# A change to a kernel

A Trainium2 kernel in raw Bass. Each change is traced through the code before it is run; then its result is given, and at the end why.

## The inputs

From the reference program:

~~~python
kernel_name = 'mk_adaln_d1_jaxref_r8_b6ec93'
~~~

The reference program's inputs, by name, type and shape:

~~~text
L0_attn_x: float32 [1, 2048, 128]
L0_attn_Wq: float32 [128, 1024]
L0_attn_bq: float32 [1024]
L0_attn_Wk: float32 [128, 256]
L0_attn_bk: float32 [256]
L0_attn_Wv: float32 [128, 256]
L0_attn_bv: float32 [256]
L0_attn_Wo: float32 [1024, 128]
L0_attn_bo: float32 [128]
L0_ffn_gate: float32 [128, 8]
L0_ffn_experts_w1: float32 [8, 128, 512]
L0_ffn_experts_w2: float32 [8, 512, 128]
L0_ffn_experts_w3: float32 [8, 128, 512]
L0_c: float32 [1, 128]
L0_wmod: float32 [128, 768]
~~~

## The kernel

This version passes the check below. Parts that the changes do not touch are left out, as marked.

~~~python
from contextlib import ExitStack
import numpy as np
import concourse.bass as bass
from concourse import mybir
ALU = mybir.AluOpType
ACT = mybir.ActivationFunctionType
AX = mybir.AxisListType
F32 = mybir.dt.float32
F32R = mybir.dt.float32r
BF16 = mybir.dt.bfloat16
P = 128
BANK = 512
HEAD = 64
# ... lines 14 to 23 left out
def constants(tokens):
    cos, sin = rotary_tables(tokens)
    row, col = np.arange(P)[:, None], np.arange(P)[None, :]
# ... lines 27 to 33 left out
def block_kernel(nc, x_in, Wq, bq, Wk, bk, Wv, bv, Wo, bo, gate, w1, w2, w3, c, wmod,
                 cos, sin, ident_in, causal_in, out):
    T, E = x_in.shape[1], x_in.shape[2]
    GROUPS = Wk.shape[1] // HEAD
    QH = Wq.shape[1] // HEAD // GROUPS
    PAIRS = QH // 2
    TILES = T // P
    QK = (QH + 1) * HEAD
    QKV = QK + HEAD
    NX, INNER = w1.shape[0], w1.shape[2]
    IT = INNER // P
    TB = BANK // P
    SCORE_BANKS, RING_BANKS = 2, 4
    CHUNKS = TILES // TB
# ... lines 48 to 50 left out
    N_J = CHUNKS * PAIRS
    def weight(x):
        if x[0] in ("s", "max"):
            _, J, m, t, b = x if x[0] == "max" else (x[0], x[1], x[4], x[3], x[2])
            part = 1.0 if b < J % N_J // PAIRS else ((t + 1) if x[0] == "max" else (TB - t)) / TB
# ... lines 56 to 70 left out
    def tail_steps(J):
        steps = [("sum", J, m, piece) for m in range(2) for piece in range(3)]
        steps += [("rowsum", J), ("norm", J)]
        return steps + ([("out", J // PAIRS)] if J % PAIRS == PAIRS - 1 else [])
    def diag_steps(J):
        if J // PAIRS == CHUNKS - 1:
            return [("diagsum", J, m, part) for m in range(2) for part in range(2)]
        return [("poolsum", J, m, J // PAIRS) for m in range(2)]
    main = []
    starts, pending = [], []
    for J in PAIR_STEPS:
        starts.append(len(main))
        for q in range(J // PAIRS + 1):
            for r in range(TB):
# ... lines 85 to 90 left out
                pending = [("pv", J, q, r)]
    starts.append(len(main))
    before = np.cumsum([0.0] + [weight(x) for x in main])
    begin = [float(before[k]) for k in starts]
    begin.append(begin[-1] + 30.0)
    def place(items, lo, hi):
        at = [begin[int(x)] + (x % 1) * (begin[int(x) + 1] - begin[int(x)]) for x in (lo, hi)]
        ends = np.cumsum([weight(x) for x in items])
        return [(at[0] + (at[1] - at[0]) * float(end - weight(x) / 2) / float(ends[-1]), x)
                for x, end in zip(items, ends)]
    def merge(*placed):
        return [x for _, x in sorted((y for items in placed for y in items), key=lambda y: y[0])]
    end = N_J
    side = [
        place(maxima(2, 0), 0.05, 0.99),
        place([("qmax", 2, 0)] + maxima(2, 1), 1.01, 1.74),
        place(parts(2), 0.6, 2.59), place(turned(2), 2.59, 3.05), place(parts(3), 3.23, 4.08),
# ... lines 108 to 126 stand in the diff
        i = TILES + k
        lead_in += [("proj", i)] * (k < 2 * TB) + [("low", i - 1)] * (0 < k <= 2 * TB) + [("qk", i - 2)] * (k > 1)
        if k % 2 and k // 2 in range(1, 4):
            lead_in.append(("modulation", k // 2 - 1))
        if k > TB + 1:
# ... lines 132 to 137 stand in the diff
            self.at = {}
            number = {}
            for x in order:
                self.at[x] = number.setdefault(x[0], 0)
                number[x[0]] += 1
            self.number = number
            self.slot_at, self.engine_of = {}, []
            for x in order:
                for key, engine in {
                    "proj": [(x, "dve")], "qk": [(("q",) + x[1:], "act"), (("k",) + x[1:], "act")],
                    "max": [(x, "dve")], "qmax": [(x, "act")], "rowsum": [(x, "dve")],
                    "out": [(x, "dve")],
                }.get(x[0], []):
# ... lines 151 to 174 stand in the diff
        def sem(name):
            return ctx.enter_context(nc.semaphore(name))
        PS = ctx.enter_context(nc.psum_tensor("PS", [P, 8, BANK], F32))
        SCORES, RING, AV = 0, 2, 6
        ident = sb("ident", [P, P])
        ident16 = sb("ident16", [P, P], BF16)
# ... lines 181 to 189 stand in the diff
        modcol = sb("modcol", [P, 4])
        gates = sb("gates", [P, 2, E])
        XA = sb("XA", [P, TILES, E])
        hT = sb("hT", [P, TILES, P])
# ... lines 194 to 201 left out
        k_split = sb("k_split", [P, TB, 2, P], F32R)
        q_max = sb("q_max", [P, 2, TB, QH, P], F32R)
# ... lines 204 to 211 stand in the diff
        inv_rows = sb("inv_rows", [P, BANK])
        attnT = sb("attnT", [P, PAIRS, BANK])
        full = sb("full", [P, QUADS, TB, BANK])
        diag = sb("diag", [P, 2, TB, BANK])
        X = full[:, 0].rearrange("p a b -> p (a b)").rearrange("p (i e) -> p i e", e=E)
        normed = [full[:, n].rearrange("p a b -> p (a b)").rearrange("p (i e) -> p i e", e=E)
                  for n in (3, 0)]
        wmod_sb = full[:, 1].rearrange("p a b -> p (a b)")[:, 0:6 * E]
        causal = full[:, 2, 0, 0:2 * P].rearrange("p (a b) -> p a b", b=P)
        silu_c, bo_sb, gate_bo = (full[:, 2, 1, n * P:(n + 1) * P] for n in range(3))
# ... lines 222 to 229 left out
        hT_hi, hT_lo = KT[:, 0, :], KT[:, 1, :]
# ... lines 231 to 234 left out
        logits, rank, tok_w = (full[:, 5, 3, n * TILES * NX:(n + 1) * TILES * NX]
# ... lines 236 to 241 left out
        dve_chain, silu_c_ready, mod_filled, mod_ready = (
            sem("dve_chain"), sem("silu_c_ready"), sem("mod_filled"), sem("mod_ready"))
        var_ready, std_ready, norm_ready = sem("var_ready"), sem("std_ready"), sem("norm_ready")
        norm_transposed, hT_ready = sem("norm_transposed"), sem("hT_ready")
        q_scaled, masks_ready, modcol_ready = sem("q_scaled"), sem("masks_ready"), sem("modcol_ready")
        proj_added, pool_chain, rotated_ready, pool_added = (
            sem("proj_added"), sem("pool_chain"), sem("rotated_ready"), sem("pool_added"))
        ring_filled, ring_act, ring_dve, vector_chain = (
            sem("ring_filled"), sem("ring_act"), sem("ring_dve"), sem("vector_chain"))
        max_ready, scores_ready, probs_ready, pv_done = (
# ... lines 252 to 259 stand in the diff
        w2_ready, w13_ready = sem("w2_ready"), sem("w13_ready")
        hT_rounded, hT_split, w_rounded = sem("hT_rounded"), sem("hT_split"), sem("w_rounded")
        gu_filled, silu_ready, hidden_ready = sem("gu_filled"), sem("silu_ready"), sem("hidden_ready")
        y_filled, y_added = sem("y_filled"), sem("y_added")
# ... lines 264 to 285 stand in the diff
        UNITS = CHUNKS * IT
        @block.sync
        def _(sp):
            sp.dma_start(X[:], x_in[0].rearrange("(i p) e -> p i e", p=P)).then_inc(ld_x, 16)
            sp.dma_start(wmod_sb[:], wmod).then_inc(ld_mod, 16)
            sp.dma_start(c_sb[:], c.rearrange("a e -> e a")).then_inc(ld_mod, 16)
# ... lines 292 to 298 stand in the diff
                sp.dma_start(w1_sb[:, b, :], w1[bass.ds(e, 1)].rearrange("o h i -> h (o i)")).then_inc(ld_w[b], 16)
# ... lines 300 to 318 stand in the diff
                e0 = turn * 2
                for b in range(2):
                    sp.wait_ge(y_filled, (e0 + b + 1) * CHUNKS)
                    load_expert(e0 + 2 + b, b)
            for ch in range(CHUNKS):
                sp.wait_ge(y_added, (NX - 1) * TILES + (ch + 1) * TB)
                sp.dma_start(out[0].rearrange("(i p) e -> p i e", p=P)[:, ch * TB:(ch + 1) * TB],
                             XA[:, ch * TB:(ch + 1) * TB]).then_inc(stored, 16)
            sp.wait_ge(stored, CHUNKS * 16)
        @block.gpsimd
        def _(pool):
            chain = [0]
            def link(ins):
# ... lines 332 to 358 stand in the diff
                            pool.wait_ge(pv_done, n.at["pv", J, q, TB - 1] + 1)
                            a, b = quad_of[J, m, q] % QUADS, quad_of[J, m, q - 1] % QUADS
                            nc.gpsimd.tensor_tensor(full[:, a], full[:, a], full[:, b], ALU.add)\
                              .then_inc(pool_added, 1)
                            continue
                        pool.wait_ge(probs_ready, n.at["s", J, ch, TB - 1, m] + 1)
                        acc = full[:, acc_quad(J, m)]
                        if ch:
                            pool.wait_ge(pv_done, n.at["pv", J, ch - 1, TB - 1] + 1)
                            for r in range(TB):
                                last = nc.gpsimd.tensor_tensor(acc[:, r, r * P:BANK], acc[:, r, r * P:BANK],
                                                               diag[:, m, r, r * P:BANK], ALU.add)
                        else:
                            for r in range(0, TB, 2):
# ... lines 373 to 381 stand in the diff
                    pool.wait_ge(low_ready, n.at[x] - 1)
                    pool.wait_ge(q_max_ready, n.at[x] - 1)
                qk = qkv_sb[:, i % 2, :].rearrange("p (h n) -> p h n", n=HEAD)
                rc = rot_cos[:].rearrange("p (h n) -> p h n", n=HEAD)
                rs = rot_sin[:].rearrange("p (h n) -> p h n", n=HEAD)
                ro = rotated[:, i % 2].rearrange("p (h n) -> p h n", n=HEAD)
                halves = 2 * (QH + 1)
                link(nc.gpsimd.tensor_tensor(rot_cos[:].rearrange("p (h n) -> p h n", n=HALF),
                                             qkv_sb[:, i % 2, :].rearrange("p (h n) -> p h n", n=HALF),
                                             cos_sb[:, i:i + 1, :].broadcast_to([P, halves, HALF]), ALU.mult))
                for lo, hi in ((0, HALF), (HALF, HEAD)):
                    sn = sin_sb[:, i:i + 1, lo:hi].broadcast_to([P, QH + 1, HALF])
                    done = link(nc.gpsimd.tensor_tensor(rs[:, :, lo:hi], qk[:, :, HALF - lo:HEAD - lo], sn, ALU.mult))
                pool.wait_ge(pool_chain, done)
                done = link(nc.gpsimd.tensor_tensor(ro, rc, rs, ALU.add))
# ... lines 397 to 405 stand in the diff
            def split_w(b, e):
                for parts, w in ((w1_parts, w1_sb), (w3_parts, w3_sb)):
# ... lines 408 to 433 left out
        def _(act):
            for w, b, at in ((Wq, bq, slice(0, QH * HEAD)), (Wk, bk, slice(QH * HEAD, QK)), (Wv, bv, slice(QK, QKV))):
                act.dma_start(wqkv[:, 0:GROUPS, at], w.rearrange("e (g n) -> e g n", g=GROUPS)).then_inc(ld_attn, 16)
                act.dma_start(bqkv[:, 0:GROUPS, at], b.rearrange("(g n) -> g n", g=GROUPS).partition_broadcast(P))\
                   .then_inc(ld_attn, 16)
            act.dma_start(cos_sb[:], cos.rearrange("(i p) d -> p i d", p=P)).then_inc(ld_attn, 16)
# ... lines 440 to 480 stand in the diff
                                act.wait_ge(pool_added, n.at["poolsum", oJ, om, oq + 1] + 1)
                            else:
                                act.wait_ge(quad_added, n.at["quadsum", oJ, om, TB - 1] // TB + 1)
                    act.wait_ge(scores_ready, n.at[x] + 1)
# ... lines 485 to 499 stand in the diff
                    act.wait_ge(ring_filled, n.slot_at["k", x[1] - TB] + 1)
                q = rotated[:, b % 2, 0:QH * HEAD].rearrange("p (h n) -> p h n", n=HEAD)
                k = rotated[:, b % 2, QH * HEAD:QK].unsqueeze(1).broadcast_to([P, 2, HEAD])
# ... lines 503 to 529 stand in the diff
            nc.scalar.activation(tok_w[:], logits[:], ACT.Exp).then_inc(exp_logits, 1)
            with act.Fori(0, NX // 2) as turn:
                e0 = turn * 2
                for u in range(2 * UNITS):
                    act.wait_ge(gu_filled, e0 * UNITS + u + 1)
                    nc.scalar.activation(silu_g[:, u % 2, :], PS[:, 2 * (u % 2), :], ACT.Silu).then_inc(silu_ready, 1)
        @block.vector
        def _(dve):
            chain = [0]
            def link(ins):
                chain[0] += 1
                ins.then_inc(dve_chain, 1)
                dve.wait_ge(dve_chain, chain[0])
            def tile_stats(source, tiles):
                for i in tiles:
                    last = nc.vector.bn_stats(stats[:, i, :], source[:, i, :])
                link(last)
# ... lines 547 to 560 stand in the diff
                    last.then_inc(norm_ready, 1)
            def modulation(part):
                if part == 0:
# ... lines 564 to 572 left out
                    nc.vector.memset(PS[:, AV + 1, :], 0.0)
                    link(nc.vector.tensor_tensor(gate_bo[:], gates[:, 0, :], bo_sb[:], ALU.mult))
# ... lines 575 to 581 stand in the diff
            dve.wait_ge(ld_x, 16)
            tile_stats(X, range(TILES))
# ... lines 584 to 586 left out
            nc.vector.tensor_scalar(modcol[:, 1:4:2], PS[:, 5, 1:4:2], 1.0, None, ALU.add).then_inc(modcol_ready, 1)
# ... lines 588 to 597 left out
            vlinks = [0]
            def vlink(ins):
# ... lines 600 to 606 stand in the diff
                kind = x[0]
# ... lines 608 to 623 stand in the diff
                    dve.wait_ge(parts_ready, n.at[x] + 1)
                    nc.vector.tensor_tensor(q_split[:, b, :, 1, :],
                                            rotated[:, b % 2, 0:QH * HEAD].rearrange("p (h n) -> p h n", n=HEAD),
                                            q_split[:, b, :, 0, :].bitcast(F32), ALU.subtract)
                    nc.vector.tensor_tensor(k_split[:, b, 1, 0:HEAD], rotated[:, b % 2, QH * HEAD:QK],
                                            k_split[:, b, 0, 0:HEAD].bitcast(F32), ALU.subtract).then_inc(low_ready, 1)
                elif kind == "max":
                    _, J, m, t, b = x
                    ch = J % N_J // PAIRS
                    bank = ring_wait(x)
                    width = BANK if b < ch else (t + 1) * P
# ... lines 635 to 647 left out
                elif kind == "quadsum":
                    _, J, m, k = x
                    q = CHUNKS - 2
                    if k == 0:
                        dve.wait_ge(pv_done, n.at["pv", J, q, TB - 1] + 1)
                        dve.wait_ge(pool_added, n.at["poolsum", J, m, q - 1] + 1)
                    a, b = quad_of[J, m, q] % QUADS, quad_of[J, m, q - 1] % QUADS
                    last = nc.vector.tensor_tensor(full[:, a, k], full[:, a, k], full[:, b, k], ALU.add)
                    if k == TB - 1:
# ... lines 657 to 663 stand in the diff
                        dve.wait_ge(quad_added, n.at["quadsum", J, m, TB - 1] // TB + 1)
                    for r in ((0, 3), (1, 2))[part]:
                        last = nc.vector.tensor_tensor(acc[:, r, r * P:BANK], acc[:, r, r * P:BANK],
                                                       diag[:, m, r, r * P:BANK], ALU.add)
                    if part == 1:
# ... lines 669 to 677 stand in the diff
                            dve.wait_ge(diag_added, n.at["diagsum", J, m, 1] // 2 + 1)
                    if ch == 0:
                        if piece == 2:
                            nc.vector.tensor_tensor(acc[:, 0, 2 * P:BANK], acc[:, 0, 2 * P:BANK],
                                                    acc[:, 1, 2 * P:BANK], ALU.add).then_inc(sum_ready, 1)
                    elif piece < 2:
                        ins = nc.vector.tensor_tensor(acc[:, piece], acc[:, piece], acc[:, piece + 2], ALU.add)
                        if piece == 1:
                            vlink(ins)
                    else:
                        nc.vector.tensor_tensor(acc[:, 0], acc[:, 0], acc[:, 1], ALU.add).then_inc(sum_ready, 1)
                elif kind == "rowsum":
                    J = x[1]
                    bank = ring_wait(x)
                    nc.vector.transpose(sum_cols[:], PS[:, bank, :]).then_inc(ring_dve, 1)
                    dve.wait_ge(ring_dve, n.emptied(x)[1])
                    vlink(nc.vector.reciprocal(inv_cols[:], sum_cols[:, 0:BANK:32]))
                    vlink(nc.vector.transpose(inv_rows[:].rearrange("p (a b) -> p a b", b=32),
# ... lines 696 to 703 stand in the diff
                    bank = ring_wait(x)
                    ch = x[1]
                    i = ch % CHUNKS * TB
# ... lines 707 to 735 stand in the diff
                                        logits[:, :, 0:j + 1], ALU.is_gt)
                if j + 1 < NX:
# ... lines 738 to 779 left out
            turn_of(NX - 2, True)
        @block.tensor
# ... lines 782 to 803 stand in the diff
            pe.wait_ge(masks_ready, 1)
            known = {}
            def need(s, value):
# ... lines 807 to 813 stand in the diff
                        engine = n.engine_of[k - RING_BANKS]
                        need(ring_sem[engine], n.engine_of[:k - RING_BANKS + 1].count(engine))
                    return RING + k % RING_BANKS
                def taken(key):
                    if key in n.slot_at:
                        engine, count = n.emptied(key)
                        need(ring_sem[engine], count)
# ... lines 821 to 828 stand in the diff
                    bank = ring_bank(("q", i))
                    for h in range(QH):
# ... lines 831 to 833 left out
                    last.then_inc(ring_filled, 1)
                    bank = ring_bank(("k", i))
# ... lines 836 to 839 left out
                elif kind == "max":
# ... lines 841 to 843 left out
                    bank = ring_bank(x)
# ... lines 845 to 852 left out
                elif kind == "qmax":
# ... lines 854 to 857 left out
                    bank = ring_bank(x)
                    for t in range(TB):
                        last = nc.tensor.transpose(PS[:, bank, t * P:(t + 1) * P],
                                                   q_max[:, J // PAIRS % 2, t, 2 * (J % PAIRS) + m, :].bitcast(F32),
                                                   ident[:])
# ... lines 863 to 870 stand in the diff
                    kt = q * TB + r
                    q0 = r * P if q == ch else 0
                    bank = SCORES + k % SCORE_BANKS
# ... lines 874 to 879 left out
                        last = nc.tensor.matmul(PS[:, bank, q0:q0 + P], ident16[:], causal16[:, 1, :],
                                                start=False, stop=True)
# ... lines 882 to 897 stand in the diff
                    J = x[1]
                    need(sum_ready, 2 * n.at[x] + 2)
                    bank = ring_bank(x)
# ... lines 901 to 904 left out
                    last.then_inc(ring_filled, 1)
                elif kind == "out":
                    ch = x[1]
                    need(attn_ready, n.at["norm", PAIRS * ch + PAIRS - 1] + 1)
                    bank = ring_bank(x)
# ... lines 910 to 939 stand in the diff
            def gate_up(e0, u, first=False):
                b, it, ch = u // UNITS, u % IT, u % UNITS // IT
# ... lines 942 to 997 left out
    for i, (shape, dtype) in enumerate(_OUTS):
# ... lines 999 to 1003 left out
~~~

## The check

Each version is built for the chip and then run in the instruction-level simulator with its race detector on. The run must end, and the outputs must be finite and agree with the reference within bounds. A version can fail by a data race, a semaphore race, a deadlock, NaN or inf, wrong values, a read of memory that it has not written, or a refusal by the build. The simulator fills memory that was never written with NaN and refuses most reads of bytes that still belong to an earlier tile.

## Change 1, to the kernel above

~~~diff
--- before.py
+++ after.py
@@ -108,19 +108,24 @@
         place(turned(3), 3.84, 4.87),
         place(max_steps(3), 2.01, 2.95), place(max_steps(4), 2.82, 3.88), place(max_steps(5), 4.02, 4.88),
         place(max_steps(6), 4.89, 5.72), place(max_steps(7), 5.77, 6.8),
+        place(diag_steps(5), 6.05, 6.1), place(tail_steps(5), 6.22, 6.84),
+        place(diag_steps(6) + tail_steps(6), 7.0, 7.48),
+        place(diag_steps(7), 8.01, 8.38),
+    ] + [place([("qmax", J, 1)], J - 0.03, J - 0.02) for J in range(2, N_J)]\
+      + [place(diag_steps(J), J + 1.02, J + 1.1) for J in range(5)]\
+      + [place(tail_steps(J), J + 1.36, J + 2.02) for J in range(5)]
+    next_group = [
         place(parts(CHUNKS), 6.19, 7.16), place(turned(CHUNKS), 7.32, 7.47), place(max_steps(end), 7.4, 7.71),
         place(parts(CHUNKS + 1), 7.42, 8.14), place(maxima(end + 1, 0) + maxima(end + 1, 1), 7.77, 7.85),
         place([("qmax", end, 1)], 7.71, 7.79),
         place(turned(CHUNKS + 1), 8.0, 8.36), place([("qmax", end + 1, m) for m in range(2)], 8.4, 8.7),
-        place(diag_steps(5), 6.05, 6.1), place(tail_steps(5), 6.22, 6.84),
-        place(diag_steps(6) + tail_steps(6), 7.0, 7.48),
-        place(tail_steps(-1), 0.02, 1.1), place(diag_steps(7), 8.01, 8.38),
-    ] + [place([("qmax", J, 1)], J - 0.03, J - 0.02) for J in range(2, N_J)]\
-      + [place(diag_steps(J), J + 1.02, J + 1.1) for J in range(5)]\
-      + [place(tail_steps(J), J + 1.36, J + 2.02) for J in range(5)]
-    closing = tail_steps(-1)
-    body = [("values",)] + merge([(float(b), x) for b, x in zip(before, main)], [(begin[end], x) for x in pending],
-                                 *side)
+    ]
+    def group_order(*more):
+        return merge([(float(b), x) for b, x in zip(before, main)], [(begin[end], x) for x in pending],
+                               *side, *more)
+    def of_group(order, g):
+        per_group = {"proj": TILES, "low": TILES, "qk": TILES, "out": CHUNKS}
+        return [x if x[0] == "modulation" else (x[0], x[1] + g * per_group.get(x[0], N_J)) + x[2:] for x in order]
     lead_in = []
     maxima_first = max_steps(end) + [("qmax", end, 1)] + max_steps(end + 1) + [("qmax", end + 1, 1)]
     for k in range(2 * TB + 2):
@@ -132,6 +137,11 @@
             n = len(maxima_first) // TB if k < 2 * TB + 1 else len(maxima_first)
             lead_in += maxima_first[:n]
             maxima_first = maxima_first[n:]
+    last_tail = place(tail_steps(-1), 0.02, 1.1)
+    steps = of_group(lead_in, -1)
+    for g in range(GROUPS):
+        steps += of_group(group_order(*([last_tail] if g else []),
+                                      *(next_group if g < GROUPS - 1 else [place(tail_steps(end - 1), 8.4, 8.9)])), g)
     class Counts:
         def __init__(self, order):
             self.order = order
@@ -151,24 +161,24 @@
                     self.slot_at[key] = len(self.engine_of)
                     self.engine_of.append(engine)
             self.vector_links = sum((x[0] == "maxed" and x[1] % N_J >= PAIRS)
-                                    + (x[0] == "sum" and x[1] not in range(PAIRS) and x[3] == 1)
+                                    + (x[0] == "sum" and x[1] % N_J not in range(PAIRS) and x[3] == 1)
                                     + 2 * (x[0] == "rowsum")
                                     for x in order)
         def emptied(self, key):
             n = self.slot_at[key]
             return self.engine_of[n], self.engine_of[:n + 1].count(self.engine_of[n])
+    def local(J):
+        return J % N_J // PAIRS
     QUADS = 7
     quad_of, quad_owner = {}, []
-    for x in body:
+    for x in steps:
         if x[0] == "s" and x[3] == 0:
             _, J, q, _, m = x
-            if q < J // PAIRS or q == 0:
+            if q < local(J) or q == 0:
                 quad_of[J, m, q] = len(quad_owner)
                 quad_owner.append((J, m, q))
     def acc_quad(J, m):
-        J = J % N_J
-        return quad_of[J, m, max(J // PAIRS - 1, 0)] % QUADS
-    assert len(quad_owner) % QUADS == 0
+        return quad_of[J, m, max(local(J) - 1, 0)] % QUADS
     with ExitStack() as ctx:
         def sb(name, shape, dt=F32):
             return ctx.enter_context(nc.sbuf_tensor(name, shape, dt))
@@ -181,9 +191,9 @@
         causal16 = sb("causal16", [P, 2, P], BF16)
         cos_sb = sb("cos_sb", [P, TILES, HALF])
         sin_sb = sb("sin_sb", [P, TILES, HEAD])
-        wqkv = sb("wqkv", [P, GROUPS + 1, QKV])
-        bqkv = sb("bqkv", [P, GROUPS + 1, QKV])
-        wo_sb = sb("wo_sb", [P, 1 + GROUPS, PAIRS, E])
+        wqkv = sb("wqkv", [P, GROUPS, QKV])
+        bqkv = sb("bqkv", [P, GROUPS, QKV])
+        wo_sb = sb("wo_sb", [P, GROUPS, PAIRS, E])
         c_sb = sb("c_sb", [P, 1])
         ones = sb("ones", [P, HEAD])
         gate_sb = sb("gate_sb", [P, NX])
@@ -204,8 +214,10 @@
         QT = sb("QT", [P, 2, QH, BANK], F32R)
         QMT = sb("QMT", [P, QH, BANK], F32R)
         KT = sb("KT", [P, 2, T], F32R)
-        V = sb("V", [P, TILES, HEAD])
-        V_next = sb("V_next", [P, 2 * TB, HEAD])
+        V = sb("V", [P, TILES + 2 * TB, HEAD])
+        def values(i):
+            g, t = divmod(i, TILES)
+            return t + TILES if t < 2 * TB and g % 2 else t
         part_max = sb("part_max", [P, TB, CHUNKS])
         sum_cols = sb("sum_cols", [P, BANK])
         inv_cols = sb("inv_cols", [P, BANK // 32])
@@ -252,8 +264,7 @@
             sem("max_ready"), sem("scores_ready"), sem("probs_ready"), sem("pv_done"))
         diag_added, sum_ready, attn_ready = sem("diag_added"), sem("sum_ready"), sem("attn_ready")
         quad_added = sem("quad_added")
-        engine_through, group_go, pads_ready, values_ready = (
-            sem("engine_through"), sem("group_go"), sem("pads_ready"), sem("values_ready"))
+        pads_ready = sem("pads_ready")
         parts_ready, low_ready, q_max_ready = sem("parts_ready"), sem("low_ready"), sem("q_max_ready")
         router_filled, logits_ready, exp_logits = sem("router_filled"), sem("logits_ready"), sem("exp_logits")
         ld_w = [sem("ld_w0"), sem("ld_w1")]
@@ -264,22 +275,11 @@
         stored = sem("stored")
         block = ctx.enter_context(nc.Block())
         POOL_OPS = 4
-        def loop_sems(n):
-            k = n.number
-            return [
-                (proj_added, k.get("proj", 0)), (pool_chain, POOL_OPS * k.get("proj", 0)),
-                (rotated_ready, k.get("proj", 0)), (pool_added, k.get("poolsum", 0)),
-                (diag_added, k.get("diagsum", 0) // 2),
-                (quad_added, k.get("quadsum", 0) // TB),
-                (ring_filled, len(n.engine_of)), (ring_act, n.engine_of.count("act")),
-                (ring_dve, n.engine_of.count("dve")), (vector_chain, n.vector_links),
-                (max_ready, k.get("maxed", 0)), (scores_ready, k.get("s", 0)), (probs_ready, k.get("s", 0)),
-                (pv_done, k.get("pv", 0)), (sum_ready, k.get("sum", 0) // 3),
-                (attn_ready, k.get("norm", 0)), (values_ready, k.get("values", 0)),
-                (parts_ready, k.get("low", 0)), (low_ready, k.get("low", 0)), (q_max_ready, k.get("low", 0)),
-            ]
         ring_sem = {"act": ring_act, "dve": ring_dve}
-        lead, loop, last_out = Counts(lead_in), Counts(body), Counts(closing)
+        n = Counts(steps)
+        out_bank = RING + n.slot_at["out", GROUPS * CHUNKS - 1] % RING_BANKS
+        ROUTER = RING + (out_bank - RING + 1) % RING_BANKS
+        NORM_BANKS = (SCORES, SCORES + 1, AV, AV + 1)
         NORM_PASSES = [(0, range(CHUNKS)), (1, range(CHUNKS - 1)), (1, range(CHUNKS - 1, CHUNKS))]
         def tiles_of(chunks):
             return slice(chunks[0] * TB, (chunks[-1] + 1) * TB)
@@ -292,7 +292,7 @@
             sp.dma_start(ident[:], ident_in).then_inc(ld_const, 16)
             sp.dma_start(causal[:], causal_in).then_inc(ld_const, 16)
             sp.dma_start(bo_sb[:], bo.partition_broadcast(P)).then_inc(ld_const, 16)
-            sp.dma_start(wo_sb[:, 1:1 + GROUPS], Wo.rearrange("(g j p) e -> p g j e", p=P, j=PAIRS))\
+            sp.dma_start(wo_sb[:], Wo.rearrange("(g j p) e -> p g j e", p=P, j=PAIRS))\
               .then_inc(ld_const, 16)
             sp.dma_start(gate_sb[:], gate).then_inc(ld_const, 16)
             def load_expert(e, b):
@@ -300,19 +300,8 @@
                 sp.dma_start(w3_sb[:, b, :], w3[bass.ds(e, 1)].rearrange("o h i -> h (o i)")).then_inc(ld_w[b], 16)
                 sp.dma_start(w2_sb[:, b, :, :], w2[bass.ds(e, 1)].rearrange("o (t p) h -> p (o t) h", p=P))\
                   .then_inc(ld_w[b], 16)
-            def end_walk(n):
-                for s, count in loop_sems(n):
-                    if count:
-                        sp.wait_ge(s, count)
-                sp.wait_ge(engine_through, 4)
-                for s, count in loop_sems(n):
-                    if count:
-                        sp.sem_clear(s)
-                sp.sem_clear(engine_through)
-                sp.sem_inc(group_go, 1)
-            end_walk(lead)
-            with sp.Fori(0, GROUPS) as g:
-                end_walk(loop)
+            sp.wait_ge(pv_done, n.number["pv"])
+            sp.wait_ge(sum_ready, n.number["sum"] // 3)
             for b in range(2):
                 load_expert(b, b)
             with sp.Fori(0, NX // 2 - 1) as turn:
@@ -332,27 +321,20 @@
                 chain[0] += 1
                 ins.then_inc(pool_chain, 1)
                 return chain[0]
-            nc.gpsimd.memset(wqkv[:, GROUPS, :], 0.0)
-            nc.gpsimd.memset(bqkv[:, GROUPS, :], 0.0)
-            nc.gpsimd.memset(wo_sb[:, 0], 0.0)
-            nc.gpsimd.memset(ones[:], 1.0)
             nc.gpsimd.memset(k_split[:, :, 1, HEAD:HEAD + 1].bitcast(F32), 1.0)
             nc.gpsimd.memset(k_split[:, :, 1, HEAD + 1:P].bitcast(F32), 0.0)
             nc.gpsimd.memset(q_max[:, :, :, :, HEAD + 1:P].bitcast(F32), 0.0)
             for r in range(1, TB):
                 nc.gpsimd.memset(diag[:, :, r, 0:r * P], 0.0)
-            for m in range(2):
-                nc.gpsimd.memset(full[:, acc_quad(-1, m)], 1.0)
-            nc.gpsimd.memset(attnT[:], 0.0).then_inc(pads_ready, 1)
+            nc.gpsimd.memset(ones[:], 1.0).then_inc(pads_ready, 1)
             pool.wait_ge(ld_attn, 128)
-            def walk(n, ends):
-                chain[0] = 0
+            def walk():
                 for x in n.order:
                     if x[0] == "proj":
-                        rotary(n, x)
+                        rotary(x)
                     elif x[0] == "poolsum":
                         _, J, m, q = x
-                        ch = J // PAIRS
+                        ch = local(J)
                         if q > 1:
                             pool.wait_ge(pool_added, n.at["poolsum", J, m, q - 1] + 1)
                         if q < ch:
@@ -373,9 +355,7 @@
                                 last = nc.gpsimd.tensor_tensor(acc[:, r // 2, r * P:BANK], diag[:, m, r, r * P:BANK],
                                                                diag[:, m, r + 1, r * P:BANK], ALU.add)
                         last.then_inc(pool_added, 1)
-                pool.sem_inc(engine_through, 1)
-                pool.wait_ge(group_go, ends)
-            def rotary(n, x):
+            def rotary(x):
                 i = x[1] % TILES
                 pool.wait_ge(proj_added, n.at[x] + 1)
                 if n.at[x] >= 2:
@@ -397,9 +377,7 @@
                 assert chain[0] == POOL_OPS * (n.at[x] + 1)
                 pool.wait_ge(pool_chain, done)
                 pool.sem_inc(rotated_ready, 1)
-            walk(lead, 1)
-            with pool.Fori(0, GROUPS) as g:
-                walk(loop, g + 2)
+            walk()
             def gate_w2(b):
                 nc.gpsimd.tensor_tensor(w2_gated[:, b], w2_sb[:, b],
                                         gates[:, 1:2, :].broadcast_to([P, IT, E]), ALU.mult).then_inc(w2_ready, 1)
@@ -440,41 +418,39 @@
             act.dma_start(sin_sb[:], sin.rearrange("(i p) d -> p i d", p=P)).then_inc(ld_attn, 16)
             act.wait_ge(ld_mod, 32)
             nc.scalar.activation(silu_c[:], c_sb[:, 0:1].broadcast_to([P, P]), ACT.Silu).then_inc(silu_c_ready, 1)
-            def norm(n):
-                k, chunks = NORM_PASSES[n]
-                act.wait_ge(var_ready, n + 1)
+            def norm(part):
+                k, chunks = NORM_PASSES[part]
+                act.wait_ge(var_ready, part + 1)
                 nc.scalar.activation(rstd[:, tiles_of(chunks)], moments[:, tiles_of(chunks), 1], ACT.Sqrt)\
                   .then_inc(std_ready, 1)
                 if k == 0:
                     act.wait_ge(modcol_ready, 1)
                 for r in chunks:
                     act.wait_ge(norm_transposed, k * CHUNKS + r + 1)
-                    nc.scalar.activation(hT[:, r * TB:(r + 1) * TB, :].rearrange("p a b -> p (a b)"), PS[:, r, :],
+                    nc.scalar.activation(hT[:, r * TB:(r + 1) * TB, :].rearrange("p a b -> p (a b)"), PS[:, NORM_BANKS[r], :],
                                          ACT.Identity, bias=modcol[:, 2 * k:2 * k + 1],
                                          scale=modcol[:, 2 * k + 1:2 * k + 2]).then_inc(hT_ready, 1)
                     if k == 1:
-                        nc.scalar.activation(hT_hi[:, r * BANK:(r + 1) * BANK], PS[:, r, :],
+                        nc.scalar.activation(hT_hi[:, r * BANK:(r + 1) * BANK], PS[:, NORM_BANKS[r], :],
                                              ACT.Identity, bias=modcol[:, 2:3], scale=modcol[:, 3:4])\
                           .then_inc(hT_rounded, 1)
             norm(0)
-            def ring_to(n, dst, key, width, shape=None):
+            def ring_to(dst, key, width, shape=None):
                 slot = n.slot_at[key]
                 act.wait_ge(ring_filled, slot + 1)
                 src = PS[:, RING + slot % RING_BANKS, 0:width]
                 if shape:
                     src = src.rearrange("p (a b) -> p a b", a=shape)
                 nc.scalar.activation(dst, src, ACT.Copy).then_inc(ring_act, 1)
-            def exps(n, x):
+            def exps(x):
                 _, J, q, r, m = x
-                ch = J // PAIRS
+                ch = local(J)
                 bank = SCORES + n.at[x] % SCORE_BANKS
                 if q < ch:
                     k = quad_of[J, m, q]
-                    if r == 0 and k in (QUADS - 2, QUADS - 1):
-                        act.wait_ge(ring_filled, n.slot_at["rowsum", -1] + 1)
                     if r == 0 and k >= QUADS:
                         oJ, om, oq = quad_owner[k - QUADS]
-                        if oq >= oJ // PAIRS - 1:
+                        if oq >= local(oJ) - 1:
                             act.wait_ge(ring_filled, n.slot_at["rowsum", oJ] + 1)
                         else:
                             if ("poolsum", oJ, om, oq + 1) in n.at:
@@ -485,15 +461,15 @@
                     nc.scalar.activation(full[:, k % QUADS, r, :], PS[:, bank, :], ACT.Exp).then_inc(probs_ready, 1)
                 else:
                     if r == 0 and J > 0:
-                        act.wait_ge(pv_done, n.at["pv", J - 1, (J - 1) // PAIRS, TB - 1] + 1)
-                        if ("poolsum", J - 1, m, (J - 1) // PAIRS) in n.at:
-                            act.wait_ge(pool_added, n.at["poolsum", J - 1, m, (J - 1) // PAIRS] + 1)
+                        act.wait_ge(pv_done, n.at["pv", J - 1, local(J - 1), TB - 1] + 1)
+                        if ("poolsum", J - 1, m, local(J - 1)) in n.at:
+                            act.wait_ge(pool_added, n.at["poolsum", J - 1, m, local(J - 1)] + 1)
                         else:
                             act.wait_ge(diag_added, n.at["diagsum", J - 1, m, 1] // 2 + 1)
                     act.wait_ge(scores_ready, n.at[x] + 1)
                     nc.scalar.activation(diag[:, m, r, r * P:BANK], PS[:, bank, r * P:BANK], ACT.Exp)\
                       .then_inc(probs_ready, 1)
-            def round_parts(n, x):
+            def round_parts(x):
                 b, ch = x[1] % TB, x[1] // TB
                 act.wait_ge(rotated_ready, n.at[x] + 1)
                 if ("k", x[1] - TB) in n.slot_at:
@@ -503,27 +479,21 @@
                 nc.scalar.copy(q_split[:, b, :, 0, :], q)
                 nc.scalar.copy(k_split[:, b, 0, :].rearrange("p (a n) -> p a n", a=2), k).then_inc(parts_ready, 1)
                 nc.scalar.copy(q_max[:, ch % 2, b, :, 0:HEAD], q).then_inc(q_max_ready, 1)
-            def walk(n, ends):
+            def walk():
                 for x in n.order:
                     if x[0] == "low":
-                        round_parts(n, x)
+                        round_parts(x)
                     elif x[0] == "qk":
                         i = x[1] % TILES
                         ch, t = divmod(i, TB)
-                        ring_to(n, QT[:, ch % 2, :, t * P:(t + 1) * P], ("q",) + x[1:], QH * P, QH)
-                        ring_to(n, KT[:, :, i * P:(i + 1) * P], ("k",) + x[1:], 2 * P, 2)
+                        ring_to(QT[:, ch % 2, :, t * P:(t + 1) * P], ("q",) + x[1:], QH * P, QH)
+                        ring_to(KT[:, :, i * P:(i + 1) * P], ("k",) + x[1:], 2 * P, 2)
                     elif x[0] == "qmax":
-                        ring_to(n, QMT[:, 2 * (x[1] % PAIRS) + x[2], :], x, BANK)
+                        ring_to(QMT[:, 2 * (x[1] % PAIRS) + x[2], :], x, BANK)
                     elif x[0] == "s":
-                        exps(n, x)
-                    elif x[0] == "values":
-                        nc.scalar.copy(V[:, 0:2 * TB, :], V_next[:]).then_inc(values_ready, 1)
-                act.sem_inc(engine_through, 1)
-                act.wait_ge(group_go, ends)
+                        exps(x)
             act.wait_ge(pads_ready, 1)
-            walk(lead, 1)
-            with act.Fori(0, GROUPS) as g:
-                walk(loop, g + 2)
+            walk()
             norm(1)
             norm(2)
             act.wait_ge(logits_ready, 1)
@@ -547,14 +517,14 @@
                 for i in tiles:
                     last = nc.vector.bn_aggr(moments[:, i, :], stats[:, i, :])
                 link(last)
-            def norm_scale(n):
-                t = tiles_of(NORM_PASSES[n][1])
+            def norm_scale(part):
+                t = tiles_of(NORM_PASSES[part][1])
                 nc.vector.tensor_scalar(moments[:, t, 1], moments[:, t, 1], LN_EPS, None, ALU.add)\
                   .then_inc(var_ready, 1)
-                dve.wait_ge(std_ready, n + 1)
+                dve.wait_ge(std_ready, part + 1)
                 link(nc.vector.reciprocal(rstd[:, t], rstd[:, t]))
-            def normalise(source, to, n):
-                for r in NORM_PASSES[n][1]:
+            def normalise(source, to, part):
+                for r in NORM_PASSES[part][1]:
                     for i in range(r * TB, (r + 1) * TB):
                         last = nc.vector.tensor_scalar(to[:, i, :], source[:, i, :], moments[:, i, 0:1],
                                                        rstd[:, i:i + 1], ALU.subtract, ALU.mult)
@@ -575,7 +545,7 @@
                 elif part == 1:
                     nc.vector.tensor_tensor(XA[:], X[:], gate_bo[:].unsqueeze(1).broadcast_to([P, TILES, E]), ALU.add)
                 else:
-                    for g in range(1, 1 + GROUPS):
+                    for g in range(GROUPS):
                         last = nc.vector.tensor_tensor(wo_sb[:, g], wo_sb[:, g],
                                                        gates[:, 0:1, :].broadcast_to([P, PAIRS, E]), ALU.mult)
                     last.then_inc(mod_ready, 1)
@@ -600,7 +570,7 @@
                 vlinks[0] += 1
                 ins.then_inc(vector_chain, 1)
                 dve.wait_ge(vector_chain, vlinks[0])
-            def step(n, x, g):
+            def step(x):
                 def ring_wait(key):
                     dve.wait_ge(ring_filled, n.slot_at[key] + 1)
                     return RING + n.slot_at[key] % RING_BANKS
@@ -608,16 +578,14 @@
                 if kind == "modulation":
                     modulation(x[1])
                 elif kind == "proj":
-                    i = x[1]
+                    g, i = divmod(x[1], TILES)
                     bank = ring_wait(x)
                     if n.at[x] >= 2:
                         dve.wait_ge(rotated_ready, n.at[x] - 1)
                     nc.vector.tensor_tensor(qkv_sb[:, i % 2, :], PS[:, bank, 0:QK],
-                                            bqkv[:, bass.ds(g, 1), 0:QK].rearrange("p o n -> p (o n)"), ALU.add)\
+                                            bqkv[:, g, 0:QK], ALU.add)\
                       .then_inc(proj_added, 1)
-                    v = V[:, i, :] if i < TILES else V_next[:, i - TILES, :]
-                    nc.vector.tensor_tensor(v, PS[:, bank, QK:QKV],
-                                            bqkv[:, bass.ds(g, 1), QK:QKV].rearrange("p o n -> p (o n)"), ALU.add)\
+                    nc.vector.tensor_tensor(V[:, values(x[1]), :], PS[:, bank, QK:QKV], bqkv[:, g, QK:QKV], ALU.add)\
                       .then_inc(ring_dve, 1)
                 elif kind == "low":
                     b = x[1] % TB
@@ -657,7 +625,7 @@
                         last.then_inc(quad_added, 1)
                 elif kind == "diagsum":
                     _, J, m, part = x
-                    ch = J // PAIRS
+                    ch = local(J)
                     acc = full[:, acc_quad(J, m)]
                     if part == 0:
                         dve.wait_ge(probs_ready, n.at["s", J, ch, TB - 1, m] + 1)
@@ -669,9 +637,9 @@
                         last.then_inc(diag_added, 1)
                 elif kind == "sum":
                     _, J, m, piece = x
-                    ch = J // PAIRS
+                    ch = local(J)
                     acc = full[:, acc_quad(J, m)]
-                    if piece == 0 and J >= 0:
+                    if piece == 0:
                         if ("poolsum", J, m, ch) in n.at:
                             dve.wait_ge(pool_added, n.at["poolsum", J, m, ch] + 1)
                         else:
@@ -696,8 +664,7 @@
                                               inv_cols[:].unsqueeze(2).broadcast_to([P, BANK // 32, 32])))
                 elif kind == "norm":
                     J = x[1]
-                    if J >= 0:
-                        dve.wait_ge(pv_done, n.at["pv", J, J // PAIRS, TB - 1] + 1)
+                    dve.wait_ge(pv_done, n.at["pv", J, local(J), TB - 1] + 1)
                     nc.vector.tensor_tensor(attnT[:, J % PAIRS, :], PS[:, AV + J % 2, :], inv_rows[:], ALU.mult)\
                       .then_inc(attn_ready, 1)
                 elif kind == "out":
@@ -707,29 +674,19 @@
                     rows = XA[:, i:i + TB, :].rearrange("p a b -> p (a b)")
                     nc.vector.tensor_tensor(rows, rows, PS[:, bank, :], ALU.add).then_inc(ring_dve, 1)
             dve.wait_ge(pads_ready, 1)
-            def walk(n, g, ends):
-                vlinks[0] = 0
-                for x in n.order:
-                    step(n, x, g + 1 if x[0] == "proj" and x[1] >= TILES else g)
-                dve.sem_inc(engine_through, 1)
-                dve.wait_ge(group_go, ends)
-            walk(lead, -1, 1)
-            with dve.Fori(0, GROUPS) as g:
-                walk(loop, g, g + 2)
-            vlinks[0] = 0
-            for x in last_out.order:
-                if x[0] == "rowsum":
+            for x in n.order:
+                if x == ("rowsum", GROUPS * N_J - 1):
                     tile_stats(XA, range(TILES - TB))
                     norm_scale(1)
-                elif x[0] == "out":
+                elif x == ("out", GROUPS * CHUNKS - 1):
                     normalise(XA, normed[1], 1)
-                step(last_out, x, GROUPS)
-            dve.wait_ge(ring_dve, last_out.emptied(("out", -1))[1])
+                step(x)
+            dve.wait_ge(ring_dve, n.emptied(("out", GROUPS * CHUNKS - 1))[1])
             tile_stats(XA, range(TILES - TB, TILES))
             norm_scale(2)
             normalise(XA, normed[1], 2)
             dve.wait_ge(router_filled, 1)
-            link(nc.vector.tensor_copy(logits[:], PS[:, 5, 0:TILES * NX].rearrange("p (t x) -> p t x", x=NX)))
+            link(nc.vector.tensor_copy(logits[:], PS[:, ROUTER, 0:TILES * NX].rearrange("p (t x) -> p t x", x=NX)))
             for j in range(NX):
                 of_j = logits[:, :, j:j + 1]
                 nc.vector.tensor_tensor(beats[:, :, 0:j + 1, j], of_j.broadcast_to([P, TILES, j + 1]),
@@ -782,22 +739,22 @@
         def _(pe):
             pe.wait_ge(ld_mod, 32)
             pe.wait_ge(silu_c_ready, 1)
-            for n, m in enumerate((0, 1, 3, 4)):
-                last = nc.tensor.matmul(PS[:, 5, n:n + 1], wmod_sb[:, m * E:(m + 1) * E], silu_c[:, 0:1],
+            for col, m in enumerate((0, 1, 3, 4)):
+                last = nc.tensor.matmul(PS[:, 5, col:col + 1], wmod_sb[:, m * E:(m + 1) * E], silu_c[:, 0:1],
                                         start=True, stop=True)
             last.then_inc(mod_filled, 1)
             for m in range(2):
                 last = nc.tensor.matmul(PS[:, AV + m, 0:3 * E], silu_c[:], wmod_sb[:, 3 * m * E:3 * (m + 1) * E],
                                         start=True, stop=True)
             last.then_inc(mod_filled, 1)
-            def norm(n):
-                k, chunks = NORM_PASSES[n]
+            def norm(part):
+                k, chunks = NORM_PASSES[part]
                 if k == 0:
                     pe.wait_ge(ld_const, 80)
                 for r in chunks:
                     pe.wait_ge(norm_ready, k * CHUNKS + r + 1)
                     for t in range(TB):
-                        last = nc.tensor.transpose(PS[:, r, t * P:(t + 1) * P], normed[k][:, r * TB + t, :], ident[:])
+                        last = nc.tensor.transpose(PS[:, NORM_BANKS[r], t * P:(t + 1) * P], normed[k][:, r * TB + t, :], ident[:])
                     last.then_inc(norm_transposed, 1)
             norm(0)
             pe.wait_ge(hT_ready, CHUNKS)
@@ -807,7 +764,7 @@
                 if known.get(id(s), 0) < value:
                     known[id(s)] = value
                     pe.wait_ge(s, value)
-            def step(n, x, g):
+            def step(x):
                 def ring_bank(key):
                     k = n.slot_at[key]
                     if k >= RING_BANKS:
@@ -821,8 +778,7 @@
                 kind = x[0]
                 if kind == "proj":
                     nc.tensor.matmul(PS[:, ring_bank(x), 0:QKV], hT[:, x[1] % TILES, :],
-                                     wqkv[:, bass.ds(g, 1), :].rearrange("p o n -> p (o n)"),
-                                     start=True, stop=True).then_inc(ring_filled, 1)
+                                     wqkv[:, x[1] // TILES, :], start=True, stop=True).then_inc(ring_filled, 1)
                 elif kind == "qk":
                     i = x[1]
                     need(low_ready, n.at["low", i] + 1)
@@ -863,8 +819,8 @@
                     last.then_inc(ring_filled, 1)
                 elif kind == "s":
                     _, J, q, r, m = x
-                    ch, h, k = J // PAIRS, 2 * (J % PAIRS) + m, n.at[x]
-                    taken(("k", ch * TB + TB - 1))
+                    ch, h, k = local(J), 2 * (J % PAIRS) + m, n.at[x]
+                    taken(("k", J // PAIRS * TB + TB - 1))
                     taken(("qmax", J, m))
                     if k >= SCORE_BANKS:
                         need(probs_ready, k - SCORE_BANKS + 1)
@@ -882,16 +838,16 @@
                     last.then_inc(scores_ready, 1)
                 elif kind == "pv":
                     _, J, q, r = x
-                    ch = J // PAIRS
+                    ch = local(J)
                     need(probs_ready, n.at["s", J, q, r, 1] + 1)
-                    need(values_ready, 1)
-                    if q == 0 and r == 0 and J >= 1:
+                    if q == 0 and r == 0 and J >= 2:
                         need(attn_ready, n.at["norm", J - 2] + 1)
                     kt = q * TB + r
                     q0 = r * P if q == ch else 0
                     for m in range(2):
                         pT = full[:, quad_of[J, m, q] % QUADS, r, :] if q < ch else diag[:, m, r, q0:BANK]
-                        last = nc.tensor.matmul(PS[HEAD * m:HEAD * (m + 1), AV + J % 2, q0:BANK], V[:, kt, :],
+                        last = nc.tensor.matmul(PS[HEAD * m:HEAD * (m + 1), AV + J % 2, q0:BANK],
+                                                V[:, values(J // N_J * TILES + kt), :],
                                                 pT, start=(kt == 0), stop=(kt == ch * TB + TB - 1))
                     last.then_inc(pv_done, 1)
                 elif kind == "rowsum":
@@ -910,30 +866,19 @@
                     for t in range(TB):
                         for j in range(PAIRS):
                             last = nc.tensor.matmul(PS[:, bank, t * P:(t + 1) * P], attnT[:, j, t * P:(t + 1) * P],
-                                                    wo_sb[:, bass.ds(g + (ch >= 0), 1), j, :]
-                                                    .rearrange("p o n -> p (o n)"),
+                                                    wo_sb[:, ch // CHUNKS, j, :],
                                                     start=(j == 0), stop=(j == PAIRS - 1))
                     last.then_inc(ring_filled, 1)
             pe.wait_ge(pads_ready, 1)
             pe.wait_ge(q_scaled, 1)
-            def walk(n, g, ends):
-                known.clear()
-                for x in n.order:
-                    step(n, x, g + 1 if x[0] == "proj" and x[1] >= TILES else g)
-                pe.sem_inc(engine_through, 1)
-                pe.wait_ge(group_go, ends)
-            walk(lead, -1, 1)
-            with pe.Fori(0, GROUPS) as g:
-                walk(loop, g, g + 2)
-            known.clear()
-            for x in last_out.order:
-                step(last_out, x, GROUPS)
-            for n in (1, 2):
-                norm(n)
-                for r in NORM_PASSES[n][1]:
+            for x in n.order:
+                step(x)
+            for part in (1, 2):
+                norm(part)
+                for r in NORM_PASSES[part][1]:
                     pe.wait_ge(hT_ready, CHUNKS + r + 1)
                     for i in range(r * TB, (r + 1) * TB):
-                        last = nc.tensor.matmul(PS[:, 5, i * NX:(i + 1) * NX], hT[:, i, :], gate_sb[:],
+                        last = nc.tensor.matmul(PS[:, ROUTER, i * NX:(i + 1) * NX], hT[:, i, :], gate_sb[:],
                                                 start=True, stop=True)
             last.then_inc(router_filled, 1)
             pe.wait_ge(hT_split, CHUNKS)
~~~

### Trace

1. Hunks in diff order.
- Step lists: `next_group`, `group_order`, `of_group` and `last_tail` replace `body` and `closing`. All groups become one unrolled list `steps`.
- `Counts`, `local`, `quad_of`: indices J are now global. The `% QUADS` assertion goes.
- `wqkv`, `bqkv`, `wo_sb` lose their pad entry. `V_next` folds into `V` through `values(i)`.
- Semaphores `engine_through`, `group_go`, `values_ready` and `loop_sems` go. `n`, `out_bank`, `ROUTER` and `NORM_BANKS` are new.
- SP: `end_walk` is replaced by waits on `pv_done` and `sum_ready`.
- Pool: pad memsets go, and `pads_ready` moves to the `ones` memset.
- ACT, DVE, PE: a single walk. `norm` uses `NORM_BANKS[r]`, and the router uses `ROUTER`.
- PE `pv`: `need(values_ready, 1)` goes, the attn guard starts at J >= 2, and V is indexed by `values(...)`.

2. Sizes. `place(tail_steps(end - 1), 8.4, 8.9)` and the lists up to 8 suggest N_J = 8, so CHUNKS = 4 and PAIRS = 2. TB = 512/128 = 4, so TILES = 16. `PS[:, 5, col:col+1]` receives `wmod_sb[:, m*E:(m+1)*E]` as stationary operand, and silu_c is P wide, so E = 128.

3. Renumbering. The lead-in is shifted by g = -1: proj 16..23 become 0..7, and max J = 8, 9 become 0, 1. Group 0 holds proj 8..15 and, through `next_group`, 16..23. Group 1 shifts these by 16: 24..31 and 32..39. The last group omits `next_group`. The tail of J = 7 comes in group 1 as -1 + 8 = 7, with out = -1 + 4 = 3. The last group takes its own tail at 8.4..8.9, after `diag_steps(7)` at 8.01..8.38. `begin` has an entry past index 8, so `place` has both ends. Every step occurs once.

4. V slots. Do next-group tiles overwrite values still being read? Tiles 0..7 of group 1 go to V[16..23] while group 0 reads V[0..15]. Group 2's tiles go to V[0..7] during group 1, when group 1 reads V[16..23] and V[8..15]. Tiles 8..15 of group 1 are written after their proj matmul. That matmul follows the pending pv of J = 7 in PE order, and matmuls complete in program order per the Trainium skill's TensorE page. The DVE write waits on `ring_filled`. This closes.

5. Does `pv` see V written without `values_ready`? DVE writes V in `proj` and later issues `low` with `.then_inc(low_ready, 1)`. PE's `qk` has `need(low_ready, n.at["low", i] + 1)` and precedes the scores and the pv for that tile. The removed wait covered only the removed copy.

6. Removed lead-in barrier: can a quad be overwritten before X is consumed? X is full[:,0], read by `modulation(1)` at lead-in k = 5. Maxima are emitted only for k > TB + 1 = 5, so DVE issues the J = 0 maxima afterwards. Scores go through `taken(("qmax", J, m))`, and Pool's poolsum waits on `probs_ready`. Both therefore lie behind `modulation(1)`. Good.

7. Quads. Per group each m takes (1+1+2+3)*2 = 14 quads, 28 for both, and 28 % 7 = 0, so the removed assertion still holds. The reuse wait uses `quad_owner[k - QUADS]` and `local(oJ)`, with `slot_at["rowsum", oJ]` now global. In the diag path J = 8 waits on pv of J = 7 with local(7) = 3 and on `diagsum`. Those keys exist.

8. The first pv of J = 1 no longer waits on norm -1. Bank AV+1 was last touched by the DVE memset in `modulation(0)` at k = 3. Tiles whose `low` follows k = 3 raise `low_ready` before the qk that leads to the pv. That closes too.

9. `NORM_BANKS = (SCORES, SCORES + 1, AV, AV + 1)` = (0, 1, 6, 7), formerly banks 0..3. The end passes: `norm(1)` transposes into 0, 1, 6 and `norm(2)` into 7. `normalise(XA, normed[1], 1)` comes on DVE after the last `norm` step has read PS[:, AV + J % 2], and PE waits on `norm_ready`. `ROUTER` is the ring bank after `out_bank`, so neither the last out nor the transposes share it. The end holds.

10. `norm(0)` also uses these banks. What lives in AV and AV + 1 at that time? PE issues `nc.tensor.matmul(PS[:, AV + m, 0:3 * E], silu_c[:], wmod_sb[...])` for m = 0, 1, filling columns 0..383 of banks 6 and 7 with broadcast modulation, and raises `mod_filled`. It then calls `norm(0)`. For r = 2 it transposes four tiles into bank 6, columns 0..511, and for r = 3 into bank 7. The previous code put those in banks 2 and 3.

11. Has DVE saved the gates by then? The gates sit at columns 256..383, to be kept in `gates` [P, 2, E]. In `modulation(part == 0)`, lines 564 to 572 are left out. The printed lines after them are `nc.vector.memset(PS[:, AV + 1, :], 0.0)` and `gate_bo = gates[:, 0, :] * bo_sb`. Zeroing bank 7 there means the reading of bank 7 precedes it, and `gates` gets its first printed use in that same part. The copy most plausibly stands just above. Part 0 runs at lead-in k = 3. An early copy in the unprinted lines 584 to 586 cannot be excluded, though those three lines must leave room for the norm scaling and the wait before `modcol`.

12. Order for the k = 3 read. DVE first does the `proj` steps, each waiting on `ring_filled`. PE issues those matmuls only after `norm(0)` and `pe.wait_ge(hT_ready, CHUNKS)`. So the DVE read of banks 6 and 7 always follows the transposes and ACT's reading of them. There is no unordered pair and no bank collision, but the content is normalised x rather than the gates. `PS` is one raw tensor, so no earlier-tile refusal applies.

13. Consequence: gates[:, 0] scales bo and wo, and gates[:, 1] scales `w2_gated`. All would use transposed normalised activations, which are finite. The output would differ far beyond rounding.

14. SP: the expert loads wait for all `pv_done` and `sum_ready`. The last rowsum may still read its quad. The old closing tail likewise ran after `end_walk`, and J's last quads are 26 and 27, that is 5 and 6. The placement of w1_sb is in left-out lines, so this stays open but minor.

15. Weighing: the certain effect is the overwriting of banks 6 and 7 by `norm(0)`. The likely place of the gate copy is after it, ordered by semaphores, so the forecast is finite wrong values rather than a race. A pass would need the copy to stand before `norm_ready` in unseen lines. The rest of the unrolling closes.

Verdict before the run: it gives wrong values (chance of passing: 14 in 100).

### Result

The version failed with a data race.

~~~text
PsumBankConflict: PSUM bank conflict (core 0): PE WRITE(PS) and the earlier DVE READ(PS) both use PSUM bank 2, partitions 0-31, and nothing orders them: the earlier instruction is DVE instruction #1497 and engine PE is only synchronized with DVE instructions through #1496.
Prior Instruction I-6416 : DVE TensorCopy wait:S[router_filled]>=1 out=[dt.float32@full_set+11776:[[14336, 128], [1, 128]]] in=[dt.float32@PS_set+1024:[[4096, 128], [1, 128]]]  update:S[dve_chain]++1
Current Instruction I-12750 :  PE Matmult out=[dt.float32@PS_set+1024:[[4096, 128], [1, 512]]] in=[dt.float32r@KT_set:[[4096, 128], [1, 512]], dt.float32r@QT_set+128:[[4096, 128], [1, 128]]] start_tensor_calc=True stop_tensor_calc=False tile_size=(128, 128) tile_position=(0, 0) 
~~~

## Trying a fix

PE's matmul I-12750 writes PS_set+1024, which is 1024 / BANK = bank 2. DVE instruction #1497, I-6416, copies the logits from there, and PE is synchronized with DVE only through #1496. The copy waits on `router_filled`, but nothing makes PE wait for the copy. Change 1 set this off by replacing bank 5 with `ROUTER`. The value 2 means `out_bank` 5, since (5 - 2 + 1) % 4 = 0. ACT's Silu reads banks 0 and 2, so the writer is likely `gate_up`, with the up products in 1 and 3. The router needs bank 4 or 5, away from `out_bank`: choosing 4 adds no wait. The same PSUM remapping lets `norm(0)` overwrite banks 6 and 7, where the gates likely still wait for `modulation(0)`; `NORM_BANKS` must leave them alone.

~~~diff
--- before.py
+++ after.py
@@ -279,6 +279,6 @@
         n = Counts(steps)
         out_bank = RING + n.slot_at["out", GROUPS * CHUNKS - 1] % RING_BANKS
-        ROUTER = RING + (out_bank - RING + 1) % RING_BANKS
-        NORM_BANKS = (SCORES, SCORES + 1, AV, AV + 1)
+        ROUTER = RING + 2 + (out_bank - RING + 1) % 2
+        NORM_BANKS = (SCORES, SCORES + 1, RING, RING + 1)
         NORM_PASSES = [(0, range(CHUNKS)), (1, range(CHUNKS - 1)), (1, range(CHUNKS - 1, CHUNKS))]
         def tiles_of(chunks):
~~~

`ROUTER` becomes 4, apart from `out_bank` 5, the transposes in 0 to 3 and the likely `gate_up` banks. Its last ring user, the final rowsum, is read before the `norm_ready` that PE awaits. Banks 2 and 3 were last used by a qmax and a rowsum that PE has also seen emptied. The gates in 6 and 7 survive `norm(0)`. Remaining risks are the unprinted expert accumulators in bank 4 and a hidden fault in the expert phase; both look small. Chance of passing: 84 in 100.

The patched version passed the check.

The run confirms that the bank 2 race is gone, cured by a bank that the two accesses do not share, with no wait added; the patched version was not run on a chip. The `NORM_BANKS` half rests on a guess at left-out lines, and no run tested it alone. It moves the end passes off banks 6 and 7 too, where a change to pass 0 alone would do, and it fits because `out_bank` is not 2. Pass 1 transposes into banks 0, 1 and 2 with no wait for DVE's read of the last out; pass 2, in bank 3, comes after that read.

## Why change 1 failed

The rule is the message's, and the Trainium skill's PSUM page agrees: two engines on one bank and quadrant need an order. Before the change, the literal bank 5 kept the logits copy and the expert phase's first matmuls apart; no wait did. PE raises `router_filled` and goes on past `pe.wait_ge(hT_split, CHUNKS)`, which does not cover the copy. A run on a chip could go wrong where the two overlap: that page reports `PSUM_COLLISION` and wrong reads, and the gate result can replace the logits.

The trace in hindsight. Step 9 went wrong in "The end holds." It compared the bank with the last out and the transposes, which indeed do not share it, and never with the expert phase. The number was not worked out either. Per group the ring takes 16 proj, 32 q and k, 16 qmax, 8 rowsum, 4 out and, reading `weight`'s max indices as four t for each b up to the chunk, 160 max: 236, a multiple of 4. The last slot is then 3 modulo 4, giving `out_bank` 5 and `ROUTER` 2. Step 15 carries the same error in "The rest of the unrolling closes", and so its forecast of wrong values "rather than a race" named the wrong failure.

The fault of steps 10 to 13, gates overwritten in banks 6 and 7, is likely but not confirmed, because the race ended the run before the outputs were compared. The patched version lacks it: `NORM_BANKS` is (0, 1, 2, 3) for every pass.

To carry over. When a fixed PSUM bank becomes a computed one, work out its number and compare it with the banks of the phase that follows as well as the one before. Where two engines meet in a bank and quadrant, reads included, look for a wait by the later one on the earlier access.
